# A change to a kernel

A Trainium2 kernel in raw Bass. Each change is traced through the code before it is run; then its result is given, and at the end why.

## The inputs

From the reference program:

~~~python
kernel_name = 'mk_decoder_preln_d1_seqx_r8_65db7a'
~~~

The reference program's inputs, by name, type and shape:

~~~text
x: float32 [16, 64, 512]
ctx_4096: float32 [16, 64, 512]
L0_attn_w_q: float32 [512, 4096]
L0_attn_w_k: float32 [512, 1024]
L0_attn_w_v: float32 [512, 1024]
L0_attn_w_o: float32 [4096, 512]
L0_attn_w_lq: float32 [512, 128]
L0_attn_w_lk: float32 [128, 4096]
L0_attn_w_lv: float32 [512, 4096]
L0_attn_w_lo: float32 [4096, 512]
L0_xattn_Wq: float32 [512, 64]
L0_xattn_Wk: float32 [512, 64]
L0_xattn_Wv: float32 [512, 64]
L0_xattn_Wo: float32 [64, 512]
L0_xattn_bo: float32 [64]
L0_xattn_g: float32 [1, 64, 1]
L0_ffn_w_gate: float32 [1376, 512]
L0_ffn_w_up: float32 [1376, 512]
L0_ffn_w_down: float32 [512, 1376]
L0_ffn_ri_in: int32 [512]
L0_ffn_ri_mid: int32 [1376]
~~~

## The kernel

This version passes the check below. Parts that the changes do not touch are left out, as marked.

~~~python
from contextlib import ExitStack
import numpy as np
import concourse.bass as bass
from concourse import mybir
P = 128
BATCH, SEQ, DM = 16, 64, 512
TOK = BATCH * SEQ
NT = TOK // P
KT = DM // P
HEADS, KVH, HD = 32, 8, 128
GROUP = HEADS // KVH
HB = 2 * GROUP
ITERS = HEADS // HB
SCALE = 1.0 / float(np.sqrt(HD))
WS = 64.0
PS = 1024.0
EPS = 1e-5
HALF = 512
FF = 1376
FT = -(-FF // P)
# ... lines 21 to 27 left out
F16 = mybir.dt.float16
I32 = mybir.dt.int32
C_ID, C_COS, C_SIN, C_MASK, C_ONES, C_PICK, C_END = 0, 128, 192, 256, 320, 352, 480
C_COMMON = C_ONES
# ... lines 32 to 49 left out
class Chain:
    def __init__(self, engine, sem):
        self.engine, self.sem, self.base, self.n = engine, sem, 0, 0
    def link(self, instruction):
        self.mark(instruction)
        self.wait()
    def mark(self, instruction):
        self.n += 1
        instruction.then_inc(self.sem, 1)
    def wait(self):
        self.engine.wait_ge(self.sem, self.base + self.n)
    def enter(self, start, it, per_body):
        self.base, self.n = it * per_body + start, 0
def layernorm_tile(nc, X, st, t):
    return nc.vector.bn_stats(st[:, t, :], X[:, t, :])
def layernorm_finish(chain, nc, st, mv, rs):
    chain.wait()
    for t in range(NT):
# ... lines 68 to 73 stand in the diff
            dve.wait_ge(loaded[t], 16)
        chain.mark(layernorm_tile(nc, X, st, t))
    return layernorm_finish(chain, nc, st, mv, rs)
def rows_of(i):
# ... lines 78 to 82 left out
class Pair:
    ROWS = FT
    COUNT = FT + 6
    def __init__(self, p):
        self.down = p >= FT
        if self.down:
            self.c, self.o = (p - FT) // 2, 2 * ((p - FT) % 2)
            self.tiles = range(4 * self.c, min(4 * self.c + 4, FT))
            self.n, self.w = P, min(DM, FF - DM * self.c)
        else:
            self.i, self.tiles = p, range(KT)
            self.n, self.w = rows_of(p), DM
        self.loads = 2 * len(self.tiles)
        self.parts = [slice(0, 2)] if self.w == DM else [slice(0, 1), slice(1, 2)]
    def columns(self, buf, u):
        return buf[0:self.n, u, 0:self.w].rearrange("p u (b e) -> p (u b) e", e=QB16)
    def per_block(self, buf, u):
        return buf[0:self.n, u, 0:self.w // QB16].rearrange("p u b -> p (u b)")
    def spread(self, buf, u):
# ... lines 102 to 110 stand in the diff
        def ps(name, shape, dt=F32):
            return ctx.enter_context(nc.psum_tensor(name, shape, dt))
        ident = const[:, C_ID:C_ID + P]
# ... lines 114 to 121 stand in the diff
        mv = u_rec[:, :, :].rearrange("p u b -> p (u b)")[:, 0:2 * NT].rearrange("p (t s) -> p t s", s=2)
# ... lines 123 to 138 stand in the diff
        kT, lkT = keys[:, 0:2, :], keys[:, 2:4, :]
        v = sb("v", [P, 2, 2, NT, HD], F16)
        lv = sb("lv", [P, 2, 2, NT, HD], F16)
        s_sb = sb("s_sb", [P, 2 * NT, SEQ])
# ... lines 143 to 145 left out
        pT = pT_words[:, :, :].bitcast(F16).rearrange("p (l t) (m n) -> p l (t m) n", l=2, m=2)
        xn = s_sb[:, :, :].rearrange("p a b -> p (a b)").rearrange("p (a b) -> p a b", a=2)
# ... lines 148 to 160 left out
        def token_tile(u):
            return 2 * (u % 4) + u // 4
# ... lines 163 to 168 left out
        PJ = [ps(f"PJ{i}", [P, HALF]) for i in range(2)]
        S = ps("S", [P, 2 * NT, SEQ])
# ... lines 171 to 174 left out
        OB = [ps(f"OB{i}", [P, HALF]) for i in range(2)]
# ... lines 176 to 184 left out
        var_ready, root_ready, xn_ready = sem("var_ready"), sem("root_ready"), sem("xn_ready")
        xt_psum, xt_hi, xt_lo = sem("xt_psum"), sem("xt_hi"), sem("xt_lo")
        wlq_hi, wlq_lo, lq_psum, lq_hi, lq_lo = (sem(n) for n in ("wlq_hi", "wlq_lo", "lq_psum", "lq_hi", "lq_lo"))
        wt_hi, wt_lo, kv_hi, kv_lo, o_hi, o_lo = (sem(n) for n in ("wt_hi", "wt_lo", "kv_hi", "kv_lo", "o_hi", "o_lo"))
        pj_full, pj_free = sem("pj_full"), sem("pj_free")
        q_roped, lk_roped, k_roped = sem("q_roped"), sem("lk_roped"), sem("k_roped")
        s_full, shifted, exp_done, p_ready = sem("s_full"), sem("shifted"), sem("exp_done"), sem("p_ready")
        t_full, t_free = sem("t_full"), sem("t_free")
        b_full, a_hi, a_lo = sem("b_full"), sem("a_hi"), sem("a_lo")
        out_full, x_added = sem("out_full"), sem("x_added")
        p_low, value_low = sem("p_low"), sem("value_low")
        idx_loaded, u_in, u_full = sem("idx_loaded"), sem("u_in"), sem("u_full")
        u_max, u_scaled, rec_ready, u_ratio = sem("u_max"), sem("u_scaled"), sem("u_rec_ready"), sem("u_ratio")
# ... lines 198 to 200 left out
        PJ_BODY, T_BODY = 6 * HB + 8, 2 * HB
        PJ_PRO = 10
        def value_base(it, h):
            return 4 + it * (2 * HB + 4) + 2 * h + (2 if h > 3 else 0)
        def out_before(it, h):
            return 2 * (it * HB + h - GROUP)
# ... lines 207 to 214 left out
        def _(sp):
# ... lines 216 to 227 left out
            sp.dma_start(wlq_raw[:, :, :], w_lq.rearrange("(k p) n -> p k n", p=P)).then_inc(wlq_loaded, 16)
# ... lines 229 to 232 left out
            def body(it, first, last):
                for h in range(HB):
                    if not (last and h >= HB - 2):
                        sp.wait_ge(wt_hi, it * HB + h + 1)
                        sp.wait_ge(wt_lo, it * HB + h + 1)
                        load_head(h % 2, it * HB + h + 2)
                    g = h // 4
                    if h % 4 == 0 and not (last and g == 1):
                        sp.wait_ge(kv_hi, it * 2 + g + 1)
                        sp.wait_ge(kv_lo, it * 2 + g + 1)
                        load_kv(it * 2 + g + 1)
                    if h % 4 == 1 and not (first and g == 0):
                        sp.wait_ge(o_lo, 2 * (it * 2 + g))
                        load_o(it * 2 + g)
            body(0, True, False)
# ... lines 248 to 253 stand in the diff
            pool.dma_start(idx_mid[:, 0:FT - 1], ri_mid_cols).then_inc(idx_loaded, 16)
            pool.dma_start(idx_mid[0:rows_of(FT - 1), FT - 1:FT], ri_mid_last).then_inc(idx_loaded, 16)
            pool.wait_ge(idx_loaded, 48)
            def gather(p):
                d = PAIRS[p]
                if p >= 1:
                    pool.wait_ge(u_lo, p)
                for u in range(2):
                    for k, i in enumerate(d.tiles):
# ... lines 263 to 267 left out
                        pool.indirect_dma_start(out=out, out_offset=None, in_=table[:, :],
                                                in_offset=bass.IndirectOffsetOnAxis(ap=idx, axis=0)).then_inc(u_in, 16)
            def store(p):
                d = PAIRS[p]
                pool.wait_ge(u_lo, p + 1)
                for u in range(2):
                    if d.down:
                        r = slice((d.o + u) * P, (d.o + u + 1) * P)
                        pool.dma_start(scratch_d[r, :, DM * d.c:DM * d.c + d.w], unit16[:, u, :, 0:d.w]).then_inc(u_stored, 16)
# ... lines 277 to 284 stand in the diff
        @block.scalar
        def _(act):
            def hi_of(dst, src, scale=WS):
                return nc.scalar.activation(dst, src, ACT.Copy, scale=scale)
            def unit_round(p):
                d = PAIRS[p]
                w = unit_w[0:d.n, :, 0:d.w]
                act.wait_ge(u_ratio, p + 1)
                nc.scalar.activation(w, w, ACT.Copy, scale=WS, bias=ROUND).then_inc(u_round, 1)
            def unit_high(p):
                d = PAIRS[p]
                act.wait_ge(u_quant, p + 1)
                if p >= 1:
                    act.wait_ge(u_stored, 32 * p)
                hi_of(unit16[0:d.n, :, 0, 0:d.w], unit_w[0:d.n, :, 0:d.w], 1.0).then_inc(u_hi, 1)
            def split_head(par):
                act.wait_ge(w_loaded[par], 48)
                hi_of(w16[:, par, 0], w_raw[:, par]).then_inc(wt_hi, 1)
            act.dma_start(const[:, :], const_in[:, 0:C_COMMON]).then_inc(const_loaded, 16)
            act.sem_inc(pj_free, 2)
            act.sem_inc(t_free, 2)
            act.wait_ge(var_ready, 1)
            nc.scalar.activation(rs[:, :], rs[:, :], ACT.Sqrt).then_inc(root_ready, 1)
            for u in range(NT):
                act.wait_ge(xt_psum, u + 1)
                hi_of(xt_part(0, u), wide(TB[u % 2]), 1.0).then_inc(xt_hi, 1)
                if u == 3:
                    act.wait_ge(wlq_loaded, 16)
                    hi_of(wlq[:, 0], wlq_raw[:, :]).then_inc(wlq_hi, 1)
            act.wait_ge(kv_loaded, 32)
# ... lines 315 to 321 stand in the diff
                act.wait_ge(pj_full, base + k + 1)
                src = PJ[k % 2][:, :]
                if len(dst.shape) == 3:
                    src = src.rearrange("p (t d) -> p t d", d=HD)
                ins = hi_of(dst, src, scale)
                ins.then_inc(pj_free, 1)
                return ins
            def take_swapped(base, k, plain, swapped, c):
                act.wait_ge(pj_full, base + k + 1)
# ... lines 331 to 333 left out
                hi_of(swapped[64:128, r], PJ[k % 2][0:64, :], 1.0).then_inc(pj_free, 1)
# ... lines 335 to 348 left out
            def body(it, last):
                for h in range(HB):
# ... lines 351 to 370 left out
                    if a == 1 and not (last and g == 1):
                        act.wait_ge(kv_loaded, (it * 2 + g + 2) * 32)
                        hi_of(kv16[:, 0], kv_raw[:, :]).then_inc(kv_hi, 1)
# ... lines 374 to 378 left out
                    for kind in range(2):
                        act.wait_ge(t_full, it * T_BODY + 2 * h + kind + 1)
                        hi_of(pT[:, 0, 4 * kind:4 * kind + 4, :], TB[kind][:, :, :], PS).then_inc(t_free, 1)
                    if more:
                        take(base, k + 5, lv[:, (h + 1) % 2, 0, 4:8, :], 1 / WS)
                    for j in range(4):
                        act.wait_ge(b_full, n * 4 + j + 1)
                        hi_of(head_slots(0, j // 2, g, a, j % 2), pairs(AB[j]), 1 / PS).then_inc(a_hi, 1)
                    if a == 3:
                        act.wait_ge(o_loaded, (it * 2 + g + 1) * 32)
                        for part in range(2):
# ... lines 390 to 397 stand in the diff
            def lo_of(dst, src, hi, scale):
                return nc.vector.scalar_tensor_tensor(dst, src, scale, hi, ALU.mult, ALU.subtract)
            def rope(dst, src, swapped, ready):
                d3, s3, w3 = (ap.rearrange("p (b t) -> p b t", t=SEQ) for ap in (dst, src, swapped))
                own.mark(nc.vector.tensor_tensor(d3, s3, cos8, ALU.mult))
                own.mark(nc.vector.tensor_tensor(w3, w3, sin8, ALU.mult))
                own.wait()
                ins = nc.vector.tensor_tensor(dst, dst, swapped, ALU.add)
                ins.then_inc(ready, 1)
            ins = layernorm_stats(dve, own, nc, X, st, mv, rs, x_loaded)
            ins.then_inc(var_ready, 1)
            dve.wait_ge(root_ready, 1)
            own.link(nc.vector.reciprocal(rs[:, :], rs[:, :]))
            def xt_low(u):
                dve.wait_ge(xt_hi, u + 1)
                lo_of(xt_part(1, u), wide(TB[u % 2]), xt_part(0, u), 1.0).then_inc(xt_lo, 1)
            for j in range(NT // 2):
                if j >= 1:
                    dve.wait_ge(xt_psum, 2 * j)
                for t in (2 * j, 2 * j + 1):
                    nc.vector.tensor_scalar(xn[:, t % 2, :], X[:, t, :], mv[:, t, 0:1], rs[:, t:t + 1],
                                            ALU.subtract, ALU.mult).then_inc(xn_ready, 1)
# ... lines 420 to 422 left out
                if j == 2:
                    dve.wait_ge(wlq_hi, 1)
                    lo_of(wlq[:, 1], wlq_raw[:, :], wlq[:, 0], WS).then_inc(wlq_lo, 1)
            xt_low(NT - 2)
            xt_low(NT - 1)
            dve.wait_ge(kv_hi, 1)
# ... lines 429 to 436 stand in the diff
            def value_lo(values, step, c):
                r = slice(4 * c, 4 * c + 4)
                lo_of(values[:, 1, r, :], PJ[step % 2][:, :].rearrange("p (t d) -> p t d", d=HD),
                      values[:, 0, r, :], 1 / WS).then_inc(value_low, 1)
# ... lines 441 to 449 left out
            dve.wait_ge(q_roped, 1)
# ... lines 451 to 498 left out
            def body(it, first, last):
                own.enter(PRO, it, D_BODY)
                for h in range(HB):
# ... lines 502 to 554 left out
                    for kind in range(2):
                        dve.wait_ge(t_free, it * T_BODY + 2 * h + kind + 2 + 1)
                        lo_of(pT[:, 1, 4 * kind:4 * kind + 4, :], TB[kind][:, :, :],
                              pT[:, 0, 4 * kind:4 * kind + 4, :], PS).then_inc(p_low, 1)
                    if more:
                        dve.wait_ge(q_roped, n + 1)
                        dve.wait_ge(lk_roped, n + 2)
# ... lines 562 to 564 left out
                    for j in range(4):
                        dve.wait_ge(a_hi, n * 4 + j + 1)
                        lo_of(head_slots(1, j // 2, g, a, j % 2), pairs(AB[j]),
# ... lines 568 to 570 left out
                if last:
                    assert own.n == D_BODY - 6, (own.n, D_BODY)
                else:
                    assert own.n == D_BODY, (own.n, D_BODY)
# ... lines 575 to 580 stand in the diff
                if t == 5:
                    unit_product(HEADS // 2)
# ... lines 583 to 588 stand in the diff
            def project(out, pairs, done=None):
                n, last = 0, None
                for lhs, rhs in pairs:
                    for a, b in PASSES:
# ... lines 593 to 595 left out
            def head_w(par, i):
                return lambda a: w16[:, par, a, i, :]
# ... lines 598 to 618 left out
            def step(base, k, emit, lows=None):
# ... lines 620 to 622 left out
                emit(PJ[k % 2]).then_inc(pj_full, 1)
# ... lines 624 to 632 left out
            def kv_steps(base, k, lows=None):
                step(base, k, feature_major(kv_w, 0), lows and lows[0])
                step(base, k + 1, feature_major(kv_w, 1), lows and lows[1])
                step(base, k + 2, token_major(lambda i: kv_w(KT + i), 0))
                step(base, k + 3, token_major(lambda i: kv_w(KT + i), 1))
            def q_steps(base, k, par, lows):
                step(base, k, feature_major(lambda i: head_w(par, i), 0), lows[0])
                step(base, k + 1, feature_major(lambda i: head_w(par, i), 1), lows[1])
# ... lines 641 to 647 stand in the diff
            kv_steps(0, 0)
            pe.wait_ge(wt_lo, 1)
            pe.wait_ge(lq_lo, 2)
            q_steps(0, 4, 0, (1, 2))
# ... lines 652 to 654 left out
            ORDER = [(kind, a) for a in range(GROUP) for kind in range(2)]
            def out_tile(gp, u):
                project(OB[u % 2][:, :], [
                    (lambda hl, i=i: tile_slot(hl, i[0], gp, i[1], u),
                     lambda b, i=i: o16[:, b, i[0] * GROUP + i[1], :]) for i in ORDER]).then_inc(out_full, 1)
            def unit_transposes(p):
                d = PAIRS[p]
                pe.wait_ge(u_in, 16 * sum(q.loads for q in PAIRS[:p + 1]))
# ... lines 663 to 738 left out
            for it in range(ITERS):
                body(it, it == 0, it == ITERS - 1)
            pe.wait_ge(a_lo, HEADS * 4)
            pe.wait_ge(o_lo, 4 * ITERS)
            for t in range(NT):
                if t == NT // 2:
                    unit_transposes(HEADS // 2)
# ... lines 746 to 752 stand in the diff
        def ps(name, shape, dt=F32):
            return stack.enter_context(nc.psum_tensor(name, shape, dt))
        CH = SEQ
        XH, XD = 8, 64
        HID = XH * XD
        JT = HID // P
        NN = DM // P
# ... lines 760 to 774 stand in the diff
        bo_sb = sb("x_bias", [P, 1])
        g_raw = sb("x_graw", [P, 1])
        g8 = sb("x_g8", [P, 1])
        ct = sb("x_ct", [P, 2, NN, CH])
# ... lines 779 to 791 left out
        sq = ctx_raw
# ... lines 793 to 795 left out
        inv = sb("x_inv", [P, NT, NN, 2])
        KB = [ps(f"x_KB{i}", [P, DM]) for i in range(2)]
        QB = [ps(f"x_QB{i}", [P, DM]) for i in range(2)]
        TB = [ps(f"x_TB{i}", [P, 4, P]) for i in range(2)]
# ... lines 800 to 831 stand in the diff
                    sp.wait_ge(s["g_full"], it * 2 + par + 1)
                    load_ct(par, it * 2 + par + 2)
        @block.scalar
        def _(act):
            def copy(dst, src, scale=1.0):
                return nc.scalar.activation(dst, src, ACT.Copy, scale=scale)
# ... lines 838 to 854 stand in the diff
                    c = slice(64 * r, 64 * r + 64)
                    copy(row(XS[c, bass.ds(2 * t + r, 1), :]), xn[c, :]).then_inc(s["xs_hi"], 1)
            def k_exp(n, par, j):
                act.wait_ge(s["kneg_ready"], n * JT + j + 1)
                nc.scalar.activation(ek[:, par, j, :], KB[j % 2][:, :], ACT.Exp, scale=1 / WS,
                                     bias=knmax[:, par, j:j + 1],
                                     accum_out=ksum[:, par, j:j + 1]).then_inc(s["k_free"], 1)
            def q_exp(n, par, half):
                act.wait_ge(s["q_free"], n * NN + 2 * half + 2 + 2)
                c = slice(2 * half, 2 * half + 2)
                nc.scalar.activation(qs[:, par, c, :], qs[:, par, c, :], ACT.Exp, scale=1 / WS)\
                    .then_inc(s["q_exp"], 1)
            def square(t):
                act.wait_ge(s["y_free"], t + 2)
                act.wait_ge(s["cs_lo"], BATCH)
                nc.scalar.activation(sq[:, 0, :], row(y[:, bass.ds(t, 1), :]), ACT.Square)\
                    .then_inc(s["sq_ready"], 1)
            def keep_sum(t):
                act.wait_ge(s["ss_full"], t + 1)
                copy(row(ss[:, bass.ds(t, 1), :]), YB[:, 0:2 * NN]).then_inc(s["ss_read"], 1)
            def transposed(n, k, dst):
# ... lines 876 to 890 stand in the diff
                    more = not (last and par == 1)
                    if not more:
                        square(LATE - 1)
                    for k in range(4):
# ... lines 895 to 897 left out
                    if more:
                        q_exp(n + 1, 1 - par, 0)
                        if par == 0 and not last:
                            x_high(it + 1)
                        k_exp(n + 1, 1 - par, 2)
                        k_exp(n + 1, 1 - par, 3)
                    else:
                        keep_sum(LATE - 1)
                        act.wait_ge(s["ss_read"], LATE + 1)
# ... lines 907 to 915 stand in the diff
                    copy(GT[:, :], GB[:, :]).then_inc(s["gt_ready"], 1)
                    for k in range(4):
                        transposed(n, 4 + k, qT[:, par, k, :].rearrange("p (a b) -> p a b", b=P))
                    if more:
# ... lines 920 to 928 stand in the diff
            body(NT - 1, False, True)
            square(LATE)
            act.wait_ge(s["ss_full"], NT)
            nc.scalar.activation(inv[:, LATE].rearrange("p k o -> p (k o)"), YB[:, 0:2 * NN], ACT.Sqrt)\
                .then_inc(s["ssroot_ready"], 1)
        @block.gpsimd
        def _(pool):
            def norm(n, par, half):
                pool.wait_ge(s["qrec_ready"], n * 2 + half + 1)
                c = slice(2 * half, 2 * half + 2)
# ... lines 939 to 962 stand in the diff
                gather_rows(pool, range(2 * (n - 3), min(2 * (n - 2), 2 * FT)))
            for t in range(LATE):
                pool.wait_ge(s["x_scaled"], t + 1)
                nc.gpsimd.tensor_tensor(X[:, t, :], X[:, t, :], scaled[:, t % 4, :], ALU.add).then_inc(s["x_summed"], 1)
        @block.vector
        def _(dve):
            own = Chain(dve, s["own"])
            dve.sem_inc(s["q_free"], 2)
# ... lines 971 to 979 stand in the diff
            def x_low(t):
                dve.wait_ge(s["xn_ready"], t + 1)
                for r in range(2):
                    a, b = slice(64 * r, 64 * r + 64), slice(64 - 64 * r, 128 - 64 * r)
                    dve.wait_ge(s["xs_hi"], 2 * t + r + 1)
                    nc.vector.tensor_tensor(row(XS[b, bass.ds(2 * t + r, 1), :]), xn[a, :],
                                            row(XS[a, bass.ds(2 * t + r, 1), :]), ALU.subtract).then_inc(s["xs_lo"], 1)
            def k_max(n, par, j):
                dve.wait_ge(s["k_full"], n * JT + j + 1)
                own.link(nc.vector.tensor_reduce(kmax[:, par, j:j + 1], KB[j % 2][:, :], AX.X, ALU.max))
                nc.vector.tensor_scalar(knmax[:, par, j:j + 1], kmax[:, par, j:j + 1], -1 / WS, None,
                                        ALU.mult).then_inc(s["kneg_ready"], 1)
            def q_shift(n, par, i):
                dve.wait_ge(s["q_full"], n * NN + i + 1)
                v3 = QB[i % 2][:, :].rearrange("p (h d) -> p h d", d=XD)
                own.link(nc.vector.tensor_reduce(qmax[:, i, :], v3, AX.X, ALU.max))
                nc.vector.tensor_tensor(qs[:, par, i, :].rearrange("p (h d) -> p h d", d=XD), v3,
                                        qmax[:, i, :].unsqueeze(2).to_broadcast([P, XH, XD]),
                                        ALU.subtract).then_inc(s["q_free"], 1)
            def q_sum(n, par, half):
                dve.wait_ge(s["q_exp"], n * 2 + half + 1)
                c = slice(2 * half, 2 * half + 2)
                v3 = qs[:, par, c, :].rearrange("p a (h d) -> p (a h) d", d=XD)
# ... lines 1003 to 1023 stand in the diff
                q_shift(0, 0, i)
                if i % 2:
                    q_sum(0, 0, i // 2)
            PRO = own.n
            BODY = 2 * (JT + NN + 2) + 2 * 2
            def read_y(it):
                dve.wait_ge(s["y_full"], it + 1)
                nc.vector.tensor_scalar(row(y[:, bass.ds(it, 1), :]), YB[:, :], bo_sb[:, :], None, ALU.add)\
                    .then_inc(s["y_free"], 1)
            def inverse_norm(i, lo, hi):
                dve.wait_ge(s["ssroot_ready"], i + 1)
                both = inv[:, lo:hi].rearrange("p t k o -> p (t k o)")
                own.link(nc.vector.tensor_scalar(both, both, 1e-12, None, ALU.max))
                nc.vector.reciprocal(both, both).then_inc(s["rec_ready"], 1)
            def scale(t):
                dve.wait_ge(s["bc_full"], t + 1)
                if t >= 4:
                    dve.wait_ge(s["x_summed"], t - 3)
# ... lines 1042 to 1242 left out
def weight_phase(nc, X, st, XP, gall, floor, A16, const, w16, wd16, halves, idx_in, g_mid, scratch_d, scratch_x, sem):
    with ExitStack() as stack:
        def sb(name, shape, dt=F32):
            return stack.enter_context(nc.sbuf_tensor(name, shape, dt))
        def ps(name, shape, dt=F32):
            return stack.enter_context(nc.psum_tensor(name, shape, dt))
        NB, NX, HT = 4, 2, NT // 2
# ... lines 1250 to 1259 left out
        mv = sb("p_mv", [P, NT, 2])
        rs = sb("p_rs", [P, NT])
        gmax = sb("p_gmax", [P, NT])
        down16 = sb("p_down16", [P, 2, KT, FF], F16)
        xn = sb("p_xn", [P, NX, DM])
# ... lines 1265 to 1271 left out
        var_ready, root_ready, own_sem, id_ready = sem("p_var_ready"), sem("p_root_ready"), sem("p_own"), sem("p_id_ready")
        b_full, b_act, b_dve, down_loaded = sem("p_b_full"), sem("p_b_act"), sem("p_b_dve"), sem("p_down_loaded")
        xn_ready, xt_full, xt_ready, gmax_ready = sem("p_xn_ready"), sem("p_xt_full"), sem("p_xt_ready"), sem("p_gmax_ready")
# ... lines 1275 to 1372 left out
        def _(act):
            def copy(dst, src):
                return nc.scalar.activation(dst, src, ACT.Copy)
# ... lines 1376 to 1465 left out
def feed_forward_phase(nc, X, XP, floor, A16, const, space, w16, wd16, out, sem):
    with ExitStack() as stack:
        def sb(name, shape, dt=F32):
            return stack.enter_context(nc.sbuf_tensor(name, shape, dt))
        def ps(name, shape, dt=F32):
            return stack.enter_context(nc.psum_tensor(name, shape, dt))
# ... lines 1472 to 1531 left out
        def _(act):
            def copy(dst, src, scale=1.0):
                return nc.scalar.activation(dst, src, ACT.Copy, scale=scale)
# ... lines 1535 to 1692 left out
        def _(pe):
# ... lines 1694 to 1724 left out
            def down_product(t, first):
# ... lines 1726 to 1733 left out
                ins.then_inc(s["y_full"], 1)
# ... lines 1735 to 1737 left out
def decoder_layer(nc, const_in, x_in, ctx_in, ctxT_in, w_q, w_k, w_v, w_o, w_lq, w_lk, w_lv, w_lo,
                  x_WqT, x_WkT, x_Wv, x_WoT, x_bo, x_g, wT_blocks, wdT_blocks, ri_in_cols, ri_mid_cols, ri_mid_last, out):
    scratch = [nc.dram_tensor(f"scratch{m}", (FF, 2 * DM), F16, kind="Internal").ap() for m in range(2)]
    scratch_x = [nc.dram_tensor(f"scratch_x{h}", (DM, TOK // 2), F32, kind="Internal").ap() for h in range(2)]
    scratch_d = nc.dram_tensor("scratch_d", (DM, 2, FF), F16, kind="Internal").ap()
    with ExitStack() as ctx:
        def sem(name):
            return ctx.enter_context(nc.semaphore(name))
        tile_loaded = [sem(f"tile_loaded{t}") for t in range(NT)]
        X = ctx.enter_context(nc.sbuf_tensor("X", [P, NT, DM], F32))
        const = ctx.enter_context(nc.sbuf_tensor("const", [P, C_COMMON], F32))
# ... lines 1749 to 1757 stand in the diff
        def gather_rows(pool, which):
            pool.wait_ge(u_stored, 32 * len(PAIRS))
            for m, i in (divmod(j, FT) for j in which):
                n = rows_of(i)
# ... lines 1762 to 1776 stand in the diff
    import concourse.bacc as bacc
    from concourse.bass_utils import run_bass_kernel_spmd
    nc = bacc.Bacc("TRN2", target_bir_lowering=False, num_devices=1)
    arrays, args = {}, []
    def give(name, a):
        a = np.ascontiguousarray(a)
        arrays[name] = a
        args.append(nc.dram_tensor(name, a.shape, mybir.dt.from_np(a.dtype), kind="ExternalInput").ap())
    def give_blocks(name, a, width):
        first = len(args)
# ... lines 1787 to 1803 left out
    whole = (FT - 1) * P
# ... lines 1805 to 1807 left out
    args.append(nc.dram_tensor("out", (TOK, DM), F32, kind="ExternalOutput").ap())
# ... lines 1809 to 1811 left out
~~~

## The check

Each version is built for the chip and then run in the instruction-level simulator with its race detector on. The run must end, and the outputs must be finite and agree with the reference within bounds. A version can fail by a data race, a semaphore race, a deadlock, NaN or inf, wrong values, a read of memory that it has not written, or a refusal by the build. The simulator fills memory that was never written with NaN and refuses most reads of bytes that still belong to an earlier tile. The race detector takes semaphore waits and drains, with what follows from them, as order. Queue order serves between TensorE's matmuls and transposes, except in the row-tile case below; on another engine it does not order a compute instruction's write after an earlier compute instruction's read, whatever the distance. It also counts as data races, when nothing orders them, two engines on one PSUM bank and 32-partition quadrant, reads included; two matmuls from different row tiles of one tiling mode into one bank and quadrant; and two Pool instructions in which different Q7 cores both read or both write the same 16 partitions, the cores being counted from each operand's start partition. A wait on an engine's compute instruction covers its earlier compute instructions. Most reads of SBUF or PSUM bytes last written under another tensor's name are refused, padding included.

## Change 1, to the kernel above

~~~diff
--- before.py
+++ after.py
@@ -68,6 +68,12 @@
         chain.mark(nc.vector.bn_aggr(mv[:, t, :], st[:, t, :]))
     chain.wait()
     return nc.vector.tensor_scalar(rs[:, :], mv[:, :, 1], EPS, None, ALU.add)
+def half_statistics(chain, nc, st, mv, rs, odd):
+    chain.wait()
+    for t in range(odd, NT, 2):
+        chain.mark(nc.vector.bn_aggr(mv[:, t, :], st[:, t, :]))
+    chain.wait()
+    return nc.vector.tensor_scalar(rs[:, odd::2], mv[:, odd::2, 1], EPS, None, ALU.add)
 def layernorm_stats(dve, chain, nc, X, st, mv, rs, loaded=None):
     for t in range(NT):
         if loaded:
@@ -102,9 +108,30 @@
         per = self.per_block(buf, u)
         return per.unsqueeze(2).to_broadcast([self.n, (u.stop - u.start) * self.w // QB16, QB16])
 PAIRS = [Pair(p) for p in range(Pair.COUNT)]
+class Rooms:
+    def __init__(self, whole, four, down):
+        self.whole, self.four, self.down = whole[:, :], four[:, :], down[:, :]
+        self.sides = self.down[:, 0:8 * DM]
+        self.quarter = self.down[:, 8 * DM:10 * DM]
+        self.half = self.down[:, 10 * DM:11 * DM]
+class CrossBuffers:
+    def __init__(self, rooms, const):
+        self.ctx_raw = rooms.whole.rearrange("p (t n) -> p t n", n=DM)
+        self.CS = rooms.four.bitcast(F16).rearrange("p (b n) -> p b n", n=DM)
+        self.XS = rooms.sides.bitcast(F16).rearrange("p (b n) -> p b n", n=DM)
+        self.w16 = rooms.quarter.bitcast(F16).rearrange("p (q a n) -> p q a n", q=2, a=2)
+        self.xn = rooms.half
+        self.st = const[:, C_COS:C_COS + 6 * NT].rearrange("p (t s) -> p t s", s=6)
+        self.mv = const[:, C_COS + 6 * NT:C_COS + 8 * NT].rearrange("p (t s) -> p t s", s=2)
+        self.rs = const[:, C_SIN:C_SIN + NT]
+        self.w_raw = None
+CROSS_SEMAPHORES = ("wqk_loaded wvo_loaded small_loaded own var_ready root_ready xn_ready xs_hi xs_lo cs_hi cs_lo "
+                 "wqk_hi wqk_lo u_full u_ready k_full k_free kneg_ready q_full q_free q_exp "
+                 "qrec_ready q_normed t_full t_free g_full gt_ready m_full mt_ready y_full y_free sq_ready "
+                 "ss_full rec_ready bc_full ssroot_ready const2 ss_read x_scaled x_summed").split()
 def attention_phase(nc, X, const, const_in, x_loaded, x_in, w_q, w_k, w_v, w_o, w_lq, w_lk, w_lv, w_lo,
                     idx_in, idx_mid, ri_in_cols, ri_mid_cols, ri_mid_last, wT_blocks, wdT_blocks, scratch, scratch_d,
-                    u_stored, sem):
+                    u_stored, rooms, xa, ctx_in, x_WqT, x_WkT, xs, sem):
     with ExitStack() as ctx:
         def sb(name, shape, dt=F32):
             return ctx.enter_context(nc.sbuf_tensor(name, shape, dt))
@@ -114,8 +141,8 @@
         cos8 = const[:, C_COS:C_COS + SEQ].unsqueeze(1).to_broadcast([P, BATCH, SEQ])
         mask = const[:, C_MASK:C_MASK + SEQ].unsqueeze(1).to_broadcast([P, 2 * NT, SEQ])
         sin8 = const[:, C_SIN:C_SIN + SEQ].unsqueeze(1).to_broadcast([P, BATCH, SEQ])
-        XT = sb("XT", [P, 2, KT, TOK], F16)
-        LQ = sb("LQ", [P, 2, TOK], F16)
+        XT = rooms.whole.bitcast(F16).rearrange("p (a k n) -> p a k n", a=2, k=KT)
+        LQ = [rooms.half.bitcast(F16), sb("LQ_low", [P, TOK], F16)[:, :]]
         u_scale = sb("u_scale", [P, 2, DM // QB16])
         u_rec = sb("u_rec", [P, 2, DM // QB16])
         st = u_scale[:, :, :].rearrange("p u b -> p (u b)")[:, 0:6 * NT].rearrange("p (t s) -> p t s", s=6)
@@ -123,16 +150,14 @@
         rs = u_rec[:, :, :].rearrange("p u b -> p (u b)")[:, 2 * NT:3 * NT]
         NW = 2 * KT + 1
         w_raw = sb("w_raw", [P, 2, NW, P])
+        kv_raw = sb("kv_raw", [P, 2 * KT, P])
+        xa.w_raw = kv_raw[:, :, :].rearrange("p (q k) n -> p q (k n)", q=2)
         w16 = sb("w16", [P, 2, 2, NW, P], F16)
-        kv_raw = sb("kv_raw", [P, 2 * KT, P])
-        kv16 = sb("kv16", [P, 2, 2 * KT, P], F16)
-        o_raw = sb("o_raw", [P, 2, GROUP, DM])
+        kv16 = rooms.quarter.bitcast(F16).rearrange("p (l k n) -> p l k n", l=2, k=2 * KT)
+        o_raw = rooms.sides.rearrange("p (u a n) -> p u a n", u=2, a=GROUP)
         o16 = sb("o16", [P, 2, 2 * GROUP, DM], F16)
-        q_raw = sb("q_raw", [P, TOK])
-        lk_raw = sb("lk_raw", [P, TOK])
+        q_raw, lk_raw, q_swap, lk_swap = (rooms.four[:, i * TOK:(i + 1) * TOK] for i in range(4))
         k_raw = sb("k_raw", [P, TOK])
-        q_swap = sb("q_swap", [P, TOK])
-        lk_swap = sb("lk_swap", [P, TOK])
         k_swap = sb("k_swap", [P, TOK])
         qT = sb("qT", [P, 2, TOK])
         keys = sb("keys", [P, 4, TOK])
@@ -248,6 +273,14 @@
             with sp.Fori(1, ITERS - 1) as it:
                 body(it, False, False)
             body(ITERS - 1, False, True)
+            sp.wait_ge(kv_hi, 2 * ITERS)
+            sp.wait_ge(kv_lo, 2 * ITERS)
+            for q, src in enumerate((x_WqT, x_WkT)):
+                for r in range(2):
+                    sp.dma_start(xa.w_raw[64 * r:64 * r + 64, q, :], src).then_inc(xs["wqk_loaded"], 16)
+            sp.wait_ge(pj_full, ITERS * PJ_BODY + PJ_PRO - 10)
+            for t in range(NT):
+                sp.dma_start(xa.ctx_raw[:, t, :], ctx_in[t * P:(t + 1) * P, :]).then_inc(x_loaded[t], 16)
         @block.gpsimd
         def _(pool):
             pool.dma_start(idx_in[:, :], ri_in_cols).then_inc(idx_loaded, 16)
@@ -277,8 +310,17 @@
                     else:
                         r = slice(d.i * P, d.i * P + d.n)
                         pool.dma_start(scratch[u][r, :], unit16[0:d.n, u].rearrange("p a k -> p (a k)")).then_inc(u_stored, 16)
+            def context_low(n):
+                t, r = divmod(n, 2)
+                a, b = slice(64 * r, 64 * r + 64), slice(64 - 64 * r, 128 - 64 * r)
+                pool.wait_ge(xs["cs_hi"], n + 1)
+                nc.gpsimd.tensor_tensor(xa.CS[b, n, :], xa.ctx_raw[a, t, :], xa.CS[a, n, :], ALU.subtract)\
+                    .then_inc(xs["cs_lo"], 1)
             gather(0)
             for p in range(len(PAIRS)):
+                if p == len(PAIRS) - 1:
+                    for n in range(BATCH):
+                        context_low(n)
                 store(p)
                 if p + 1 < len(PAIRS):
                     gather(p + 1)
@@ -315,7 +357,7 @@
             hi_of(kv16[:, 0], kv_raw[:, :]).then_inc(kv_hi, 1)
             for c in range(2):
                 act.wait_ge(lq_psum, c + 1)
-                hi_of(LQ[:, 0, c * HALF:(c + 1) * HALF], OB[c][:, :], 1 / WS).then_inc(lq_hi, 1)
+                hi_of(LQ[0][:, c * HALF:(c + 1) * HALF], OB[c][:, :], 1 / WS).then_inc(lq_hi, 1)
             split_head(0)
             split_head(1)
             def take(base, k, dst, scale, extra=None):
@@ -390,8 +432,23 @@
                             hi_of(o16[:, 0, part * GROUP:(part + 1) * GROUP], o_raw[:, part]).then_inc(o_hi, 1)
             for it in range(ITERS):
                 body(it, it == ITERS - 1)
+            act.wait_ge(xs["wqk_loaded"], 64)
+            hi_of(xa.w16[:, :, 0, :], xa.w_raw[:, :, :]).then_inc(xs["wqk_hi"], 1)
+            act.wait_ge(q_roped, HEADS)
+            act.wait_ge(lk_roped, HEADS)
+            for n in range(BATCH):
+                t, r = divmod(n, 2)
+                c = slice(64 * r, 64 * r + 64)
+                act.wait_ge(x_loaded[t], 32)
+                hi_of(xa.CS[c, n, :], xa.ctx_raw[c, t, :], 1.0).then_inc(xs["cs_hi"], 1)
             unit_round(HEADS // 2)
             unit_high(HEADS // 2)
+            act.wait_ge(xs["var_ready"], 1)
+            nc.scalar.activation(xa.rs[:, 0::2], xa.rs[:, 0::2], ACT.Sqrt).then_inc(xs["root_ready"], 1)
+            act.wait_ge(xs["xn_ready"], 1)
+            for r in range(2):
+                c = slice(64 * r, 64 * r + 64)
+                hi_of(xa.XS[c, r, :], xa.xn[c, :], 1.0).then_inc(xs["xs_hi"], 1)
         @block.vector
         def _(dve):
             own = Chain(dve, dve_own)
@@ -429,8 +486,8 @@
             lo_of(kv16[:, 1], kv_raw[:, :], kv16[:, 0], WS).then_inc(kv_lo, 1)
             for c in range(2):
                 dve.wait_ge(lq_hi, c + 1)
-                lo_of(LQ[:, 1, c * HALF:(c + 1) * HALF], OB[c][:, :],
-                      LQ[:, 0, c * HALF:(c + 1) * HALF], 1 / WS).then_inc(lq_lo, 1)
+                lo_of(LQ[1][:, c * HALF:(c + 1) * HALF], OB[c][:, :],
+                      LQ[0][:, c * HALF:(c + 1) * HALF], 1 / WS).then_inc(lq_lo, 1)
             for par in range(2):
                 dve.wait_ge(wt_hi, par + 1)
                 lo_of(w16[:, par, 1], w_raw[:, par], w16[:, par, 0], WS).then_inc(wt_lo, 1)
@@ -575,6 +632,8 @@
             for it in range(ITERS):
                 body(it, it == 0, it == ITERS - 1)
             o_low(2 * ITERS - 1)
+            dve.wait_ge(xs["wqk_hi"], 1)
+            lo_of(xa.w16[:, :, 1, :], xa.w_raw[:, :, :], xa.w16[:, :, 0, :], WS).then_inc(xs["wqk_lo"], 1)
             for t in range(NT):
                 if t == 4:
                     unit_scales(HEADS // 2)
@@ -583,6 +642,24 @@
                 if t == 6:
                     unit_low(HEADS // 2)
                 x_add(t, out_before(ITERS, 0) + t)
+                if t == NT - 1:
+                    break
+                dve.wait_ge(x_added, out_before(ITERS, 0) + t + 1)
+                own.mark(layernorm_tile(nc, X, xa.st, token_tile(t)))
+                if t == 4:
+                    half_statistics(own, nc, xa.st, xa.mv, xa.rs, 0).then_inc(xs["var_ready"], 1)
+                if t == 5:
+                    dve.wait_ge(xs["root_ready"], 1)
+                    own.link(nc.vector.reciprocal(xa.rs[:, 0::2], xa.rs[:, 0::2]))
+                    nc.vector.tensor_scalar(xa.xn, X[:, 0, :], xa.mv[:, 0, 0:1], xa.rs[:, 0:1],
+                                            ALU.subtract, ALU.mult).then_inc(xs["xn_ready"], 1)
+                if t == 6:
+                    dve.wait_ge(xs["xn_ready"], 1)
+                    for r in range(2):
+                        a, b = slice(64 * r, 64 * r + 64), slice(64 - 64 * r, 128 - 64 * r)
+                        dve.wait_ge(xs["xs_hi"], r + 1)
+                        nc.vector.tensor_tensor(xa.XS[b, r, :], xa.xn[a, :], xa.XS[a, r, :], ALU.subtract)\
+                            .then_inc(xs["xs_lo"], 1)
         @block.tensor
         def _(pe):
             PASSES = ((0, 0), (0, 1), (1, 0))
@@ -641,7 +718,7 @@
             def lk_steps(base, k, par):
                 for c in range(2):
                     step(base, k + 2 + c, lambda out, c=c: project(
-                        out[:, :], [(head_w(par, KT), lambda b: LQ[:, b, c * HALF:(c + 1) * HALF])]))
+                        out[:, :], [(head_w(par, KT), lambda b: LQ[b][:, c * HALF:(c + 1) * HALF])]))
             def lv_step(base, k, par, c):
                 step(base, k, token_major(lambda i: head_w(par, KT + 1 + i), c))
             pe.wait_ge(kv_lo, 1)
@@ -746,7 +823,7 @@
                 if t >= 2:
                     pe.wait_ge(x_added, out_before(ITERS, 0) + t - 1)
                 out_tile(1, t)
-def cross_phase(nc, X, stats, const, const_in, gather_rows, ctx_loaded, ctx_in, ctxT_in, WqT, WkT, Wv, WoT, bo, gain, sem):
+def cross_phase(nc, X, stats, const, const_in, gather_rows, xa, ctxT_in, Wv, WoT, bo, gain, s, sem):
     with ExitStack() as stack:
         def sb(name, shape, dt=F32):
             return stack.enter_context(nc.sbuf_tensor(name, shape, dt))
@@ -760,15 +837,7 @@
         ident = const[:, C_ID:C_ID + P]
         const_x = sb("x_const", [P, C_END - C_ONES])
         halves2 = const_x[:, 0:2]
-        st = sb("x_st", [P, NT, 6])
-        mv = sb("x_mv", [P, NT, 2])
-        rs = sb("x_rs", [P, NT])
-        xn = sb("x_xn", [P, DM])
-        ctx_raw = sb("x_ctx", [P, NT, DM])
-        XS = sb("x_XS", [P, BATCH, DM], F16)
-        CS = sb("x_CS", [P, BATCH, DM], F16)
-        w_raw = sb("x_wraw", [P, 2, HID])
-        w16 = sb("x_w16", [P, 2, 2, HID], F16)
+        mv, rs, xn, ctx_raw, XS, CS, w16 = xa.mv, xa.rs, xa.xn, xa.ctx_raw, xa.XS, xa.CS, xa.w16
         wv_sb = sb("x_wv", [64, XH, CH])
         wo_sb = sb("x_wo", [64, XH, CH])
         U = sb("x_U_sb", [P, HID])
@@ -800,32 +869,20 @@
         GB = ps("x_GB", [P, DM])
         YB = ps("x_YB", [P, DM])
         BC = (KB[1], QB[1], KB[0], QB[0])
-        names = ("wqk_loaded wvo_loaded small_loaded own var_ready root_ready xn_ready xs_hi xs_lo cs_hi cs_lo "
-                 "wqk_hi wqk_lo u_full u_ready k_full k_free kneg_ready q_full q_free q_exp "
-                 "qrec_ready q_normed t_full t_free g_full gt_ready m_full mt_ready y_full y_free sq_ready "
-                 "ss_full rec_ready bc_full ssroot_ready const2 ss_read x_scaled x_summed").split()
-        s = {n: sem("x_" + n) for n in names}
         ct_loaded = [sem("x_ct_loaded0"), sem("x_ct_loaded1")]
         block = stack.enter_context(nc.Block())
         @block.sync
         def _(sp):
-            sp.dma_start(w_raw[0:64, 0, :], WqT).then_inc(s["wqk_loaded"], 16)
-            sp.dma_start(w_raw[64:128, 0, :], WqT).then_inc(s["wqk_loaded"], 16)
-            sp.dma_start(w_raw[0:64, 1, :], WkT).then_inc(s["wqk_loaded"], 16)
-            sp.dma_start(w_raw[64:128, 1, :], WkT).then_inc(s["wqk_loaded"], 16)
-            for t in range(NT):
-                sp.dma_start(ctx_raw[:, t, :], ctx_in[t * P:(t + 1) * P, :]).then_inc(ctx_loaded[t], 16)
-                if t == 0:
-                    sp.dma_start(wv_sb[:, :, :], Wv.rearrange("(h e) c -> e h c", e=XD)).then_inc(s["wvo_loaded"], 16)
-                    sp.dma_start(wo_sb[:, :, :], WoT.rearrange("(h e) c -> e h c", e=XD)).then_inc(s["wvo_loaded"], 16)
+            sp.dma_start(wv_sb[:, :, :], Wv.rearrange("(h e) c -> e h c", e=XD)).then_inc(s["wvo_loaded"], 16)
+            sp.dma_start(wo_sb[:, :, :], WoT.rearrange("(h e) c -> e h c", e=XD)).then_inc(s["wvo_loaded"], 16)
+            def load_ct(par, b):
+                src = ctxT_in[bass.ds(b, 1), :, :].rearrange("o (k p) c -> p (o k) c", p=P)
+                sp.dma_start(ct[:, par], src).then_inc(ct_loaded[par], 16)
+            load_ct(0, 0)
             for r in range(2):
                 sp.dma_start(bo_sb[64 * r:64 * r + 64, :], bo.rearrange("(c o) -> c o", o=1)).then_inc(s["small_loaded"], 16)
                 sp.dma_start(g_raw[64 * r:64 * r + 64, :], gain.rearrange("a c o -> (a c) o")).then_inc(s["small_loaded"], 16)
             sp.dma_start(const_x[:, :], const_in[:, C_ONES:C_END]).then_inc(s["const2"], 16)
-            def load_ct(par, b):
-                src = ctxT_in[bass.ds(b, 1), :, :].rearrange("o (k p) c -> p (o k) c", p=P)
-                sp.dma_start(ct[:, par], src).then_inc(ct_loaded[par], 16)
-            load_ct(0, 0)
             load_ct(1, 1)
             with sp.Fori(0, NT - 1) as it:
                 for par in range(2):
@@ -838,17 +895,8 @@
             act.sem_inc(s["k_free"], 2)
             act.sem_inc(s["ss_read"], 1)
             act.sem_inc(s["t_free"], 2)
-            act.wait_ge(s["wqk_loaded"], 64)
-            copy(w16[:, :, 0, :], w_raw[:, :, :], WS).then_inc(s["wqk_hi"], 1)
-            def context_high(n):
-                t, r = divmod(n, 2)
-                c = slice(64 * r, 64 * r + 64)
-                act.wait_ge(ctx_loaded[t], 32)
-                copy(CS[c, n, :], ctx_raw[c, t, :]).then_inc(s["cs_hi"], 1)
-            context_high(0)
-            context_high(1)
-            act.wait_ge(s["var_ready"], 1)
-            nc.scalar.activation(rs[:, :], rs[:, :], ACT.Sqrt).then_inc(s["root_ready"], 1)
+            act.wait_ge(s["var_ready"], 2)
+            nc.scalar.activation(rs[:, 1::2], rs[:, 1::2], ACT.Sqrt).then_inc(s["root_ready"], 1)
             def x_high(t):
                 act.wait_ge(s["xn_ready"], t + 1)
                 for r in range(2):
@@ -876,15 +924,11 @@
                 act.wait_ge(s["t_full"], n * 8 + k + 1)
                 copy(dst, TB[k % 2][:, :, :]).then_inc(s["t_free"], 1)
             for j in range(JT):
-                if j == 2:
-                    x_high(0)
                 k_exp(0, 0, j)
             for half in range(2):
                 q_exp(0, 0, half)
             act.wait_ge(s["u_full"], 1)
             copy(U[:, :], GB[:, :]).then_inc(s["u_ready"], 1)
-            context_high(2)
-            context_high(3)
             def body(it, first, last):
                 for par in range(2):
                     n = it * 2 + par
@@ -907,9 +951,6 @@
                         nc.scalar.activation(inv[:, 0:LATE].rearrange("p t k o -> p (t k o)"),
                                              ss[:, :, :].rearrange("p t k -> p (t k)"), ACT.Sqrt)\
                             .then_inc(s["ssroot_ready"], 1)
-                    if first:
-                        for m in range(6 * par + 4, 6 * par + 7):
-                            context_high(m)
                     if par and not first and not last:
                         square(it - 1)
                     act.wait_ge(s["g_full"], n + 1)
@@ -920,9 +961,6 @@
                         q_exp(n + 1, 1 - par, 1)
                     if par and not first and not last:
                         keep_sum(it - 1)
-                    if first:
-                        for m in range(6 * par + 7, 6 * par + 10):
-                            context_high(m)
             body(0, True, False)
             with act.Fori(1, NT - 1) as it:
                 body(it, False, False)
@@ -939,24 +977,10 @@
                 v3 = qs[:, par, c, :].rearrange("p a (h d) -> p (a h) d", d=XD)
                 r3 = qsum[:, par, c, :].rearrange("p a h -> p (a h)").unsqueeze(2).to_broadcast([P, 2 * XH, XD])
                 nc.gpsimd.tensor_tensor(v3, v3, r3, ALU.mult).then_inc(s["q_normed"], 1)
-            def context_low(n):
-                t, r = divmod(n, 2)
-                a, b = slice(64 * r, 64 * r + 64), slice(64 - 64 * r, 128 - 64 * r)
-                pool.wait_ge(s["cs_hi"], n + 1)
-                nc.gpsimd.tensor_tensor(CS[b, n, :], ctx_raw[a, t, :], CS[a, n, :], ALU.subtract).then_inc(s["cs_lo"], 1)
-                pool.wait_ge(s["cs_lo"], n + 1)
-            for n in range(2):
-                context_low(n)
             norm(0, 0, 0)
             norm(0, 0, 1)
-            pool.wait_ge(s["q_normed"], 2)
-            context_low(2)
-            context_low(3)
             for i in range(4):
                 norm(1 + i // 2, 1 - i // 2, i % 2)
-                pool.wait_ge(s["q_normed"], 3 + i)
-                for n in range(3 * i + 4, 3 * i + 7):
-                    context_low(n)
             for n in range(3, BATCH):
                 norm(n, n % 2, 0)
                 norm(n, n % 2, 1)
@@ -971,9 +995,8 @@
             dve.sem_inc(s["y_free"], 1)
             dve.sem_inc(s["mt_ready"], 1)
             def normed(t):
-                if not (type(t) is int and t == 0):
-                    dve.wait_ge(s["xs_lo"], 2 * t)
-                    dve.wait_ge(s["xs_hi"], 2 * t)
+                dve.wait_ge(s["xs_lo"], 2 * t)
+                dve.wait_ge(s["xs_hi"], 2 * t)
                 mean = mv[:, bass.ds(t, 1), 0:1].rearrange("p o n -> p (o n)")
                 nc.vector.tensor_scalar(xn[:, :], row(X[:, bass.ds(t, 1), :]), mean, rs[:, bass.ds(t, 1)],
                                         ALU.subtract, ALU.mult).then_inc(s["xn_ready"], 1)
@@ -1003,21 +1026,14 @@
                 r2 = qsum[:, par, c, :].rearrange("p a h -> p (a h)")
                 own.link(nc.vector.tensor_reduce(r2, v3, AX.X, ALU.add))
                 nc.vector.reciprocal(r2, r2).then_inc(s["qrec_ready"], 1)
-            for t in range(NT):
-                if t == 3:
-                    dve.wait_ge(s["wqk_hi"], 1)
-                    nc.vector.scalar_tensor_tensor(w16[:, :, 1, :], w_raw[:, :, :], WS, w16[:, :, 0, :],
-                                                   ALU.mult, ALU.subtract).then_inc(s["wqk_lo"], 1)
-                own.mark(layernorm_tile(nc, X, st, t))
-            layernorm_finish(own, nc, st, mv, rs).then_inc(s["var_ready"], 1)
+            own.mark(layernorm_tile(nc, X, stats, NT - 1))
+            half_statistics(own, nc, stats, mv, rs, 1).then_inc(s["var_ready"], 1)
             k_max(0, 0, 0)
             k_max(0, 0, 1)
-            dve.wait_ge(s["root_ready"], 1)
-            own.link(nc.vector.reciprocal(rs[:, :], rs[:, :]))
-            normed(0)
+            dve.wait_ge(s["root_ready"], 2)
+            own.link(nc.vector.reciprocal(rs[:, 1::2], rs[:, 1::2]))
             k_max(0, 0, 2)
             k_max(0, 0, 3)
-            x_low(0)
             dve.wait_ge(s["small_loaded"], 64)
             own.link(nc.vector.tensor_scalar(g8[:, :], g_raw[:, :], float(np.sqrt(CH)), None, ALU.mult))
             for i in range(NN):
@@ -1749,9 +1765,14 @@
         idx_in = ctx.enter_context(nc.sbuf_tensor("p_idx_in", [P, KT], I32))
         idx_mid = ctx.enter_context(nc.sbuf_tensor("p_idx_mid", [P, FT], I32))
         u_stored = sem("u_stored")
+        rooms = Rooms(*(ctx.enter_context(nc.sbuf_tensor(n, [P, w], F32)) for n, w in
+                        (("room_whole", NT * DM), ("room_four", 4 * TOK), ("room_down", FT * DM))))
+        xa = CrossBuffers(rooms, const)
+        stats = xa.st
+        xs = {n: sem("x_" + n) for n in CROSS_SEMAPHORES}
         attention_phase(nc, X, const, const_in, tile_loaded, x_in, w_q, w_k, w_v, w_o, w_lq, w_lk, w_lv, w_lo,
                         idx_in, idx_mid, ri_in_cols, ri_mid_cols, ri_mid_last, wT_blocks, wdT_blocks, scratch, scratch_d,
-                        u_stored, sem)
+                        u_stored, rooms, xa, ctx_in, x_WqT, x_WkT, xs, sem)
         gathered = ctx.enter_context(nc.sbuf_tensor("p_gathered", [P, 2, FT * DM], F32))
         halves = [gathered[:, m, :].bitcast(F16).rearrange("p (i a k) -> p i a k", i=FT, a=2) for m in range(2)]
         g_mid = [sem("p_g_mid0"), sem("p_g_mid1")]
@@ -1762,15 +1783,13 @@
                 pool.indirect_dma_start(
                     out=halves[m][0:n, i].rearrange("p a k -> p (a k)"), out_offset=None, in_=scratch[m][:, :],
                     in_offset=bass.IndirectOffsetOnAxis(ap=idx_mid[0:n, i:i + 1], axis=0)).then_inc(g_mid[m], 16)
-        stats = ctx.enter_context(nc.sbuf_tensor("f_st", [P, NT, 6], F32))
-        cross_phase(nc, X, stats, const, const_in, gather_rows, tile_loaded, ctx_in, ctxT_in, x_WqT, x_WkT, x_Wv, x_WoT,
-                    x_bo, x_g, sem)
-        XP = ctx.enter_context(nc.sbuf_tensor("f_XP", [P, NT, DM], F32))
+        cross_phase(nc, X, stats, const, const_in, gather_rows, xa, ctxT_in, x_Wv, x_WoT, x_bo, x_g, xs, sem)
+        XP = xa.ctx_raw
         floor = ctx.enter_context(nc.sbuf_tensor("f_floor", [P, 1], F32))
-        A16 = ctx.enter_context(nc.sbuf_tensor("f_A16", [P, 2, KT, TOK], F16))
+        A16 = rooms.four.bitcast(F16).rearrange("p (a k n) -> p a k n", a=2, k=KT)
         gall = ctx.enter_context(nc.sbuf_tensor("f_gall", [P, 1], F32))
         w16 = ctx.enter_context(nc.sbuf_tensor("w16_ffn", [P, 2, 2, KT, FF], F16))
-        wd16 = ctx.enter_context(nc.sbuf_tensor("wd16_ffn", [P, 2, FT, DM], F16))
+        wd16 = rooms.down.bitcast(F16).rearrange("p (a i n) -> p a i n", a=2, i=FT)
         weight_phase(nc, X, stats, XP, gall, floor, A16[:, :, :, :], const, w16, wd16, halves, idx_in, g_mid, scratch_d, scratch_x, sem)
         feed_forward_phase(nc, X, XP, floor, A16, const, gathered[:, :, :], w16, wd16, out, sem)
 def kernel(**inputs):
~~~

### Trace

1. Hunks in order.
- `half_statistics` is new: `bn_aggr` on every second tile, then an add over `rs[:, odd::2]`.
- `Rooms` and `CrossBuffers` are new views over `room_whole`, `room_four`, `room_down` and const columns 128 to 199. The semaphore names move out to `CROSS_SEMAPHORES`.
- `XT`, high `LQ`, `kv16`, `o_raw` and `q_raw/lk_raw/q_swap/lk_swap` become room views. `kv_raw` also serves as `xa.w_raw`.
- SP gains the cross weight loads and eight context loads.
- Pool gains sixteen `context_low`.
- ACT gains weight high, `CS` high, a Sqrt and `XS` high.
- DVE gains weight low, seven `bn_stats`, half statistics, `xn`, and `XS` low.
- PE indexes `LQ[b]`.
- Cross loses those same parts. It keeps tile 7 and the odd statistics.
- At the outer level `XP`, `A16`, `wd16` and `stats` become views.

2. Sizes. `room_whole` has 4096 words. XT needs 2*4*1024 halves = 4096 words, and the context needs 8*512 = 4096. `room_four` has 4096 words: four 1024-word pieces, CS 16*512 halves, and A16 8192 halves all fit. `room_down` has 11*512 = 5632 words: sides 0..4095, quarter 4096..5119, half 5120..5631. `kv16` has 2*8*128 = 2048 halves = 1024 words; `xa.w16` has 2*2*512 halves, the same. High LQ has 1024 halves = 512 words, as does `xn`. `wd16` has 2*11*512 halves = 5632 words. The rooms hold 54 KiB. They replace 54 KiB in attention (16+2+4+16+16) and about 58 KiB in cross, so space hardly moves.

3. Is a byte read under another name? Every shared view is a slice of one room tensor, `kv_raw` or `const`, so names agree. Each cross reader's bytes are rewritten first: `CS`, `XS` and `w16` in attention, or later by `x_high` and `x_low`.

4. `kv_raw` is overwritten by `sp.dma_start(xa.w_raw...)`. SP waits for `kv_hi` and `kv_lo` at 2*ITERS = 8. ACT raises kv_hi once in the prologue and 2 per trip, minus one in the last: 1+8-1 = 8. So the wait can be met, and it comes after the last reader. The four DMAs give 64, which is what ACT awaits.

5. `xa.w16` over `kv16`. PE's last reads of kv16 lie in kv steps whose `pj_full` ACT's `take` awaited in the body. ACT writes after that. DVE's low write waits `wqk_hi`, which carries the order. DVE's last kv16 write came before kv_lo 8, which SP awaited before the DMA that ACT awaits.

6. Context loads over XT. The wait is `ITERS * PJ_BODY + PJ_PRO - 10` = 4*56+10-10 = 224. Steps run: prologue 4+2+2+2 = 10; three bodies of 6*8+8 = 56; the last lacks six of head 7 and four kv, so 46. The total is 10+168+46 = 224. Hence all XT readers on PE are finished, and 224 is reached, not exceeded. `x_loaded[t]` goes 16 to 32; its old wait for 16 is far behind.

7. `CS` over q and lk buffers. ACT waits `q_roped` and `lk_roped` at 32. The increment sits on rope's final add, after `own.wait()` on the two products. DVE waits `q_roped, n + 1` and `lk_roped, n + 2` while more heads remain (n up to 30), which agrees with 32 ropes of each. The rope calls themselves are left out. Pool's low half waits `cs_hi` n+1, so it inherits this and the context load.

8. Pool cores. The removed `pool.wait_ge(s["cs_lo"], n + 1)` deserves a test. For n=0 cores 0-3 read partitions 0-63 and write 64-127. For n=1 cores 0-3 read 64-127 and write 0-63. n=15 matches n=1. No 16-partition group is read by two different cores, nor written by two, and consecutive n touch different CS rows. A 128-partition `norm` would conflict, core 4 owning 64-79, but it sits in the next Block behind the block boundary and `qrec_ready`.

9. High `XS` over `o_raw`. ACT read o_raw for o_hi; `o_low(7)` on DVE follows it, and `xn_ready` is later on DVE. ACT waits xn_ready 1, so both engines' reads are covered. DVE's write of the other half waits `xs_hi` r+1. Its inputs `xn[a]` and `XS[a]` start in one quadrant.

10. `xn` over high LQ. Its last PE reader is head 31's lk step; ACT took it through pj_full, and DVE roped the result before t=5. Ordered.

11. Statistics over cos and sin. Writes start after the final rope, whose `own.wait()` covers both multiplications. st 128..175, mv 176..191 and rs 192..199 are disjoint, and ident and mask are untouched. `token_tile` gives 0,2,4,6,1,3,5,7, so at t=4 the even tiles are complete and `half_statistics(...,0)` aggregates 0,2,4,6. `x_added` is awaited at 56+t+1, the count x_add has just reached. Tiles 1,3,5 follow at t=4..6. Tile 7 and the odd aggregate come in cross with `var_ready` 2 and `root_ready` 2.

12. Can DVE and ACT lock? At t=5 DVE waits `root_ready` 1. ACT reaches Sqrt after `unit_high(16)`, which needs `u_quant` 17. `unit_product(16)` runs on DVE at t=5 before that wait, and `unit_low(16)` after it at t=6. If u_quant came from unit_low this would hang; its body is left out, but unit_low would have to consume the high part from unit_high, so quant before it fits unit_product. ACT's `u_ratio` 17 stems from t=4 or t=5, before the wait as well. Pool's context_low at p=16 precedes store(16), while gather(16) was issued at p=15, so PE's transposes get their input. unit_high's u_stored 512 needs stores 0..15, all issued.

13. Cross counters. xn_ready 1, xs_hi 2, xs_lo 2 and cs_lo 16 already stand, as `normed(1)` and `square` require. `PRO = own.n` is recomputed. `sq = ctx_raw` is guarded by `wait_ge(s["cs_lo"], BATCH)`. Later `stats` writes touch columns apart from mv and rs, and earlier bn_aggr reads were awaited.

14. One open point: the last store's DMA of `unit16` has no semaphore wait in attention, and only Pool awaits `u_stored` for it, in `gather_rows`. Moving tensors to rooms shifts what overlays unit16. Its allocation is left out, so the print does not show what overlays it.

15. Weighing: no printed fault found. The riskiest new access is ACT's `CS` write over the rope buffers, closed by `act.wait_ge(q_roped, HEADS)` and `act.wait_ge(lk_roped, HEADS)`. Residual risk is a race through shifted overlays or the hidden unit helpers. The forecast is that the version passes.

Verdict before the run: it passes the check (chance of passing: 73 in 100).

### Result

The version failed with a data race.

~~~text
RaceCondition: Serialization hazard (Pool instruction with Q7 core 4 reading SBUF partitions 64-79 then Pool instruction with Q7 core 0 reading SBUF partitions 64-79): the earlier instruction completes at semaphore $192 >= 2112 and engine Pool has only waited for $192 >= 2016 when the current instruction issues; two Q7 cores both reading, or both writing, the same 16 SBUF partitions at the same time can corrupt data and hang the Pool engine (seen on trn2 hardware). Make the Pool engine wait for the earlier instruction's completion before it issues the current one.
Earlier instruction:
I-785 :  PL DMACopy out=[dt.float32@unit_in_set+768:[[1024, 96], [1, 128]]] in=[dt.float32@w_down_3_set:[[128, 1376], [1, 128]], dt.int32@p_idx_mid_set+10:[[11, 96], [1, 1]], R[Pool_last_index_783]] queue=qPoolDynamic mode=Copy oob_is_err=True cce_op=AluOpType.bypass single_packet=False ant_dge_precooked=False  update:S[u_in]+=16
Current instruction:
I-789 :  PL TensorTensor wait:S[x_cs_hi]>=2 out=[dt.float16@room_four_set+512:[[8192, 64], [1, 512]]] in=[dt.float32@room_whole_set+262144:[[4096, 64], [1, 512]], dt.float16@room_four_set+524800:[[8192, 64], [1, 512]]] op=AluOpType.subtract  update:S[x_cs_lo]++1
~~~

## Trying a fix

I-785 is the last load of `gather(16)`. It reads its index from `idx_mid` on 96 partitions starting at 0, so core 4 reads 64-79. I-789 is `context_low(1)`, whose inputs start at partition 64, so core 0 reads 64-79. `u_in` ($192) ends at 16*(11*8 + 4*8 + 2*6) = 2112. `store(15)` waited `u_lo` 16, which likely brings order only up to pair 15: 16*126 = 2016. The change put the `context_low` loop between `gather(16)` and `store(16)`, whose `u_lo` wait used to come first. Pool must wait for `u_in` 2112 before the loop. That keeps the subtraction early; moving the loop behind `store(16)` would delay it. No other printed Pool place in attention mixes start partitions.

~~~diff
--- before.py
+++ after.py
@@ -320,4 +320,5 @@
             for p in range(len(PAIRS)):
                 if p == len(PAIRS) - 1:
+                    pool.wait_ge(u_in, 16 * sum(d.loads for d in PAIRS))
                     for n in range(BATCH):
                         context_low(n)
~~~

The wait covers all 132 loads, so every index read is complete before `context_low(1)` changes the start partition. `gather(16)` needs nothing later from Pool, so the count 2112 is reached and no cycle arises. No space is added. The remaining risk is a fault that this one hid: a shifted overlay of `unit16`, or a left-out line that conflicts with a room. These weigh moderately. Chance of passing: 77 in 100.

The patched version passed the check.

The run confirms the cure: the pass includes the whole program, though the patched version was not run on a chip. `gather(16)` is complete before the first operand from partition 64. The overlap of `context_low` with that gather's loads is given up, for n=0 too, where the cores already match. That 2016 comes through `u_lo` was a guess at left-out unit helpers. The feared `unit16` overlay raised no report.

## Why change 1 failed

The check's message gives the rule: two Pool instructions in which different Q7 cores both read, or both write, the same 16 partitions need a wait for the earlier one's completion between them. Before the change, `context_low` ran in cross, behind `store(16)` with its `u_lo` 17 wait.

The hazard is real on trn2. The Trainium skill's GPSIMD page says that consecutive Pool instructions are no barrier between cores; that the index read does harm rests on the message.

The trace in hindsight. Step 8 went wrong. It took the cores pairwise only among `context_low` calls and against `norm`: "No 16-partition group is read by two different cores". The indirect DMA issued just before them, with its SBUF index operand, was never compared.

Step 12 even wrote "gather(16) was issued at p=15", but used it only to rule out a deadlock. The printed `in_offset=bass.IndirectOffsetOnAxis(ap=idx, axis=0)`, the loop order `gather(p + 1)` then `context_low(n)`, and the absence of any printed `u_in` wait on Pool pointed to an open gather beside an operand from partition 64. The lines that define `idx` are left out, but the printed loads fill `idx_mid` from partition 0.

Step 15 carried the miss on: it found no printed fault and named ACT's `CS` write as the riskiest new access instead of Pool's reads from partition 64. The size sums of step 2, the `kv_hi` 8 of step 4 and the `pj_full` 224 of step 6 recount correctly.

To carry over. When an instruction is added to or moved in a Pool queue, count its cores from each operand's start partition and compare them with every Pool instruction that may still be in flight, including indirect DMAs that read an SBUF index. Where different cores both read, or both write, the same 16 partitions, find a wait on Pool, or a drain of it, that covers the earlier instruction's completion, directly or through another engine.
